# A change to a kernel

A Trainium2 kernel in raw Bass. Each change is traced through the code before it is run; then its result is given, and at the end why.

## The inputs

From the reference program:

~~~python
kernel_name = 'mk_flamingo_gated_d1_seqx_r4_434a43'
~~~

The reference program's inputs, by name, type and shape:

~~~text
x: float32 [2, 1024, 256]
ctx_1024: float32 [2, 64, 256]
mask_1x1xSxS2_fk1: float32 [1, 1, 1024, 64]
g_xattn: float32 [1]
g_ffn: float32 [1]
L0_xattn_Wq: float32 [256, 256]
L0_xattn_bq: float32 [256]
L0_xattn_Wk: float32 [256, 256]
L0_xattn_bk: float32 [256]
L0_xattn_Wv: float32 [256, 256]
L0_xattn_bv: float32 [256]
L0_xattn_Wo: float32 [256, 256]
L0_xattn_bo: float32 [256]
L0_ffn_W_fc: float32 [1024, 256]
L0_ffn_b_fc: float32 [1024]
L0_ffn_A_fc: float32 [16, 256]
L0_ffn_B_fc: float32 [1024, 16]
L0_ffn_W_proj: float32 [256, 1024]
L0_ffn_b_proj: float32 [256]
L0_ffn_A_proj: float32 [16, 1024]
L0_ffn_B_proj: float32 [256, 16]
~~~

## The kernel

This version passes the check below. Parts that the changes do not touch are left out, as marked.

~~~python
from contextlib import ExitStack
import concourse.bass as bass
from concourse import mybir
F32 = mybir.dt.float32
F32R = mybir.dt.float32r
BF16 = mybir.dt.bfloat16
ALU = mybir.AluOpType
ACT = mybir.ActivationFunctionType
AX_X = mybir.AxisListType.X
P = 128
NEG = -1000000000.0
EPS = 1e-5
QMAX = 127.0
ROUNDER = 1.5 * 2.0**23
LORA_SCALING = 2.0
EARLY = 2
EXP_AND_LN = "natural_log_exp_and_others"
SHIFT_BANKS = (5, 6)
DOWN_BANKS = (7, 4, 5, 6)
INPUT_BANKS = (7, 4)
UP_BANKS = (7, 4, 5, 6, 7, 4, 5, 6)
def bank_sequence(chunks):
    def scores(c, m):
        return [(("scores", c, m, r), r) for r in range(4)]
    def shifts(c, units):
        return [(("shiftT", c, u), SHIFT_BANKS[u % 2]) for u in units]
    def values(c, m):
        return [(("den", c, m), 2 * m), (("o", c, m), 2 * m + 1)]
    order = [("ctxT", 1), ("biasT", 0), (("first_xT", 0), 4), (("kT", 0), 2), (("first_xT", 1), 5), (("first_q", 0), 6),
             (("first_q", 1), 7), (("kT", 1), 4)]
# ... lines 31 to 33 left out
    for c in range(chunks):
        if c:
            order += shifts(c, range(8)) + values(c, 0) + values(c, 1)
            order += [(("down", c - 1, t), DOWN_BANKS[t]) for t in range(4)]
        order += [(("proj", c, pair), pair) for pair in range(2)]
        if c + 1 < chunks:
# ... lines 40 to 44 left out
        if c + 1 < chunks:
# ... lines 46 to 49 left out
            if c == 0:
                order += [("bprojT", 3)]
    return order + [(("down", chunks - 1, t), t) for t in range(4)]
def flamingo_block(nc, x, ctx, mask, g_xattn, g_ffn, Wq, bq, Wk, bk, Wv, bv, Wo, bo,
                   W_fc, b_fc, A_fc, B_fc, W_proj, b_proj, A_proj, B_proj, out):
    NB, S, D = x.shape
    KC = ctx.shape[1]
    DH = 16
    H = D // DH
    F = W_fc.shape[0]
    R = A_fc.shape[0]
    KD = D // P
    HH = H // KD
    PAIRS = HH // 2
    HP = P // 2
    FC = F // P
    T = 4
    N = T * P
    HALF = N // 2
    C = S // N
    CHUNKS = NB * C
    LAST = CHUNKS - 1
    UNITS = KD * PAIRS
    SCORE_SCALE = float(DH) ** -0.5
    assert D == 256 and KC == 64 and C == 2 and NB * KC == P and F == 1024 and UNITS == 8 and PAIRS == 4
    place, used = {}, [0] * 8
    for key, k in bank_sequence(CHUNKS):
        place[key] = (k, used[k])
        used[k] += 1
    def nth(chunk, per_chunk, k=0):
        return chunk * per_chunk + (k + 1)
    with ExitStack() as stack:
        def sb(name, shape, dt=F32):
            return stack.enter_context(nc.sbuf_tensor(name, shape, dt))
        def sem(name):
            return stack.enter_context(nc.semaphore(name))
# ... lines 86 to 93 left out
        BIASES = KD + KD + FC
# ... lines 95 to 106 left out
        A_HI, A_LO, DOWN = slice(D, D + R), slice(D + R, D + 2 * R), D + 2 * R
        wprojT = sb("wprojT", [P, FC, DOWN], F32R)
        wmax, wmax_all = sb("wmax", [P, 4]), sb("wmax_all", [P, 2])
        wscale, wscale_inv, lora_gain = sb("wscale", [P, 2]), sb("wscale_inv", [P, 2]), sb("lora_gain", [P, 2])
        ffn_gain = sb("ffn_gain", [P, 1])
        LR = 2 * 2 * 2 * R
        LOW = slice(LR // 2, LR)
        afc_sb = sb("afc_sb", [R, D])
        afcT = sb("afcT", [P, KD, 2, 2, 2, R], F32R)
        bfc_lora, bfc_parts = sb("bfc_lora", [P, FC, R]), sb("bfc_parts", [P, FC, 4, 2, R], F32R)
        bfcT = sb("bfcT", [LR, F], F32R)
        aproj_sb = sb("aproj_sb", [R, F])
        bproj_lora, bproj_parts = sb("bproj_lora", [P, KD, R]), sb("bproj_parts", [P, KD, 2, 2, 2, R], F32R)
        bprojT = sb("bprojT", [LR, D], F32R)
        x_front = sb("x_front", [P, 2, T, D])
        x_back = wproj_sb[:].rearrange("p k f -> p (k f)").rearrange("p (c t d) -> p c t d", c=2, t=T)
        x_sb = [x_front[:, 0], x_front[:, 1], x_back[:, 0], x_back[:, 1]]
        stats, moments = sb("stats", [P, 2, T, 6]), sb("moments", [P, 2, T, 2])
        var_eps, rstd = sb("var_eps", [P, 2, T]), sb("rstd", [P, 2, T])
        minus_mean, mean_off = sb("minus_mean", [P, T]), sb("mean_off", [P, T])
        normed = sb("normed", [P, 2, T, D])
        xnT = sb("xnT", [P, KD, N])
        qT = sb("qT", [P, KD, N])
        shifted = sb("shifted", [P, UNITS, T, 2, KC])
        row_max = sb("row_max", [P, UNITS, HH])
        probsT = sb("probsT", [P, KD, PAIRS, N])
        den_ln, den_guess = sb("den_ln", [P, N]), sb("den_guess", [P, N])
        oT = sb("oT", [P, KD, N])
        x2T_hi, x2T_lo = sb("x2T_hi", [P, KD, N], F32R), sb("x2T_lo", [P, KD, N], F32R)
        t1, t2 = sb("t1", [LR, N], F32R), sb("t2", [LR, N], F32R)
        t2_rows = sb("t2_rows", [P, 2, 4, 2 * R])
        h_hi, h_lo = sb("h_hi", [P, FC, N], F32R), sb("h_lo", [P, FC, N], F32R)
        wfc_int = normed[:, 1].rearrange("p t d -> p (t d)").bitcast(BF16).rearrange("p (f d) -> p f d", d=D)
        wproj_int = probsT[:, 1].rearrange("p j n -> p (j n)").bitcast(BF16)[:, 0:KD * F].rearrange("p (k f) -> p k f", f=F)
        wproj_halves = [wproj_sb[:, :, n * F // 2:(n + 1) * F // 2] for n in range(2)]
        wfc_halves = [wfc_sb[:, n * FC // 2:(n + 1) * FC // 2] for n in range(2)]
        ps = stack.enter_context(nc.psum_tensor("ps", [P, 8, 512], F32))
        bank_full = [sem(f"bank_full{k}") for k in range(8)]
        bank_free = [sem(f"bank_free{k}") for k in range(8)]
        ctx_loaded, k_loaded, v_loaded = sem("ctx_loaded"), sem("k_loaded"), sem("v_loaded")
        q_loaded, wo_loaded = sem("q_loaded"), sem("wo_loaded")
        bias_loaded, bv_loaded = sem("bias_loaded"), sem("bv_loaded")
        bo_loaded, bproj_loaded = sem("bo_loaded"), sem("bproj_loaded")
        mask_loaded, gates_loaded = sem("mask_loaded"), sem("gates_loaded")
        wfc_loaded, wproj_loaded = [sem(f"wfc_loaded{half}") for half in range(2)], sem("wproj_loaded")
        lora_a_loaded, lora_b_loaded, stored = sem("lora_a_loaded"), sem("lora_b_loaded"), sem("stored")
        x_loaded = [sem(f"x_loaded{c}") for c in range(CHUNKS)]
        x_half_loaded = [sem(f"x_half_loaded{half}") for half in range(2)]
        idents_zeroed, consts_ready, pair_ones_ready = sem("idents_zeroed"), sem("consts_ready"), sem("pair_ones_ready")
        v_zeroed, ctx_copied = sem("v_zeroed"), sem("ctx_copied")
        bias_ready, ctxT_ready, mask_ready = sem("bias_ready"), sem("ctxT_ready"), sem("mask_ready")
        gates_ready, rows_gated = sem("gates_ready"), sem("rows_gated")
        pair_rows_ready, k_blocks_ready = sem("pair_rows_ready"), sem("k_blocks_ready")
# ... lines 160 to 172 left out
        max_ready, shifted_ready = sem("max_ready"), sem("shifted_ready")
        den_ln_ready, den_guessed, den_fixed = sem("den_ln_ready"), sem("den_guessed"), sem("den_fixed")
        x_bo_ready, x2_b_ready = sem("x_bo_ready"), sem("x2_b_ready")
        x2hi_ready, t1hi_ready = sem("x2hi_ready"), sem("t1hi_ready")
# ... lines 177 to 179 left out
        def bank(key):
            return ps[:, place[key][0]]
        def freed(key):
            return bank_free[place[key][0]]
        def wait_full(engine, key):
            engine.wait_ge(bank_full[place[key][0]], place[key][1] + 1)
        def wait_read(engine, key):
            engine.wait_ge(bank_free[place[key][0]], place[key][1] + 1)
# ... lines 188 to 191 left out
        def _(sp):
# ... lines 193 to 215 left out
            for c in range(CHUNKS):
                for t in range(T):
                    wait_read(sp, ("down", c, t))
                    sp.dma_start(out_tiles[c * T + t], x_sb[c][:, t]).then_inc(stored, 16)
            sp.wait_ge(stored, 16 * T * CHUNKS)
        @block.gpsimd
        def _(pool):
# ... lines 223 to 239 left out
            def inverse_deviation(n, tiles, count):
                pool.wait_ge(moments_ready[n], count)
                nc.gpsimd.tensor_tensor(var_eps[:, n, tiles], moments[:, n, tiles, 1],
                                        epsilon[:].broadcast_to([P, tiles.stop - tiles.start]), ALU.add)\
                    .then_inc(var_eps_ready[n], 1)
                pool.wait_ge(var_eps_ready[n], count)
                nc.gpsimd.tensor_tensor(rstd[:, n, tiles], var_eps[:, n, tiles],
                                        minus_half[:].broadcast_to([P, tiles.stop - tiles.start]), ALU.pow)\
                    .then_inc(rstd_ready[n], 1)
            def mean_offsets(c):
                nc.gpsimd.tensor_scalar(minus_mean[:], moments[:, 0, :, 0], -1.0, 0.0, ALU.mult, ALU.add)\
                    .then_inc(minus_mean_ready, 1)
                pool.wait_ge(minus_mean_ready, c)
                pool.wait_ge(rstd_ready[0], c + 2)
                nc.gpsimd.tensor_tensor(mean_off[:], minus_mean[:], rstd[:, 0], ALU.mult).then_inc(mean_off_ready, 1)
            def bfc_split():
                pool.wait_ge(lora_b_loaded, 32)
                copies = bfc_lora[:].unsqueeze(2).broadcast_to([P, FC, 4, R])
                nc.gpsimd.tensor_scalar(bfc_parts[:, :, :, 0], copies, 1.0, 0.0, ALU.mult, ALU.add).then_inc(parts_high, 1)
                pool.wait_ge(parts_high, 1)
                nc.gpsimd.tensor_tensor(bfc_parts[:, :, :, 1], copies, bfc_parts[:, :, :, 0].bitcast(F32),
                                        ALU.subtract).then_inc(parts_ready, 1)
            def bproj_split():
                copies = bproj_lora[:].unsqueeze(2).unsqueeze(2).broadcast_to([P, KD, 2, 2, R])
                for g in range(2):
                    nc.gpsimd.tensor_scalar(bproj_parts[:, :, g, 0], copies[:, :, 0], 1.0, 0.0, ALU.mult, ALU.add)\
                        .then_inc(parts_high, 1)
                pool.wait_ge(parts_high, 3)
                for g in range(2):
                    nc.gpsimd.tensor_tensor(bproj_parts[:, :, g, 1], copies[:, :, 0],
                                            bproj_parts[:, :, g, 0].bitcast(F32), ALU.subtract).then_inc(parts_ready, 1)
            def shift(c, u):
                pool.wait_ge(max_ready, nth(c, UNITS, u))
                scores = shifted[:, u].rearrange("p t j k -> p (t j) k")
                nc.gpsimd.tensor_tensor(scores, scores, row_max[:, u].unsqueeze(2).broadcast_to([P, HH, KC]), ALU.subtract)\
                    .then_inc(shifted_ready, 1)
            def add_rows(c, rows, ready):
                for pair in range(2):
                    tiles = slice(2 * pair, 2 * pair + 2)
                    nc.gpsimd.tensor_tensor(x_sb[c][:, tiles], x_sb[c][:, tiles],
                                            rows[:].unsqueeze(1).broadcast_to([P, 2, D]), ALU.add).then_inc(ready, 1)
            def round_weights(n, half, w, rounded, clipped):
                pool.wait_ge(wscale_ready, n + 1)
                nc.gpsimd.tensor_scalar(w, w, wscale_inv[:, n:n + 1], ROUNDER, ALU.mult, ALU.add).then_inc(rounded, 1)
                pool.wait_ge(rounded, half + 1)
                nc.gpsimd.tensor_scalar(w, w, ROUNDER + QMAX, ROUNDER - QMAX - 1, ALU.min, ALU.max).then_inc(clipped, 1)
# ... lines 286 to 288 left out
            nc.gpsimd.tensor_scalar(ctx_twice[:], ctxT[:].unsqueeze(3).broadcast_to([P, KD, NB, 2, KC]), 1.0, 0.0,
                                    ALU.mult, ALU.add).then_inc(ctx_copied, 1)
            pool.wait_ge(mask_loaded, 16)
            nc.gpsimd.tensor_scalar(mask_neg[:], mask_neg[:], NEG, 0.0, ALU.mult, ALU.add).then_inc(mask_ready, 1)
            pool.wait_ge(rows_gated, 1)
            pool.wait_ge(normed_ready[0], T)
# ... lines 295 to 326 left out
        def _(act):
# ... lines 328 to 339 left out
            nc.scalar.activation(bk_cols, src[:, KD:2 * KD], ACT.Copy)
            nc.scalar.activation(bq_cols, src[:, 0:KD], ACT.Copy, scale=SCORE_SCALE)
            nc.scalar.activation(bfc_cols, src[:, 2 * KD:], ACT.Copy).then_inc(bias_ready, 1)
            act.wait_ge(bias_ready, 1)
# ... lines 344 to 346 left out
            def normed_transposed(c):
                for k in range(KD):
                    key = ("xT", c, k)
                    wait_full(act, key)
                    nc.scalar.activation(xnT[:, k], bank(key), ACT.Copy).then_inc(freed(key), 1)
            def first_normed_transposed(half):
                key = ("first_xT", half)
                wait_full(act, key)
                nc.scalar.activation(xnT[:, :, half * HALF:(half + 1) * HALF],
                                     bank(key).rearrange("p (k n) -> p k n", k=KD), ACT.Copy).then_inc(freed(key), 1)
            def queries_out(c, m):
                key = ("q", c, m)
                wait_full(act, key)
                nc.scalar.activation(qT[:, m], bank(key), ACT.Identity, bias=bq_cols[:, m:m + 1], scale=SCORE_SCALE)\
                    .then_inc(freed(key), 1)
            def first_queries_out(half):
                key = ("first_q", half)
                wait_full(act, key)
                nc.scalar.activation(qT[:, 0, half * HALF:(half + 1) * HALF], bank(key)[:, 0:HALF], ACT.Identity,
                                     bias=bq_cols[:, 0:1], scale=SCORE_SCALE).then_inc(freed(key), 1)
            def normalise_input(c, tiles):
                act.wait_ge(rstd_ready[0], c + 2)
                act.wait_ge(mean_off_ready, c)
                for t in tiles:
                    nc.scalar.activation(normed[:, 0, t], x_sb[c][:, t], ACT.Identity, bias=mean_off[:, t:t + 1],
                                         scale=rstd[:, 0, t:t + 1]).then_inc(normed_ready[0], 1)
            def exponentials(c, u):
                key = ("shiftT", c, u)
                wait_full(act, key)
                nc.scalar.activation(probsT[:, u // PAIRS, u % PAIRS], bank(key), ACT.Exp).then_inc(freed(key), 1)
            def guess_inverse(c, m):
                key = ("den", c, m)
                wait_full(act, key)
                nc.scalar.activation(den_ln[:], bank(key), ACT.Ln).then_inc(den_ln_ready, 1)
                act.wait_ge(den_ln_ready, nth(c, KD, m))
                if m == 1:
                    wait_read(act, ("den", c, 0))
                nc.scalar.activation(den_guess[:], den_ln[:], ACT.Exp, scale=-1.0).then_inc(den_guessed, 1)
            def copy_t2(c, t):
                act.wait_ge(down_summed, nth(c, T, t))
                nc.scalar.activation(t2_rows[:, t % 2], bank(("down", c, t))[:, D:DOWN].unsqueeze(1)
                                     .broadcast_to([P, 4, 2 * R]), ACT.Copy, scale=lora_gain[:, 1:2])\
                    .then_inc(t2_copied, 1)
            def t2_high(c, t):
                act.wait_ge(t2_turned, nth(c, T, t))
                nc.scalar.activation(t2[:, t * P:(t + 1) * P], bank(("down", c, t))[0:LR, DOWN:DOWN + P], ACT.Copy)\
                    .then_inc(t2hi_ready, 1)
            def unround_wfc(n):
                act.wait_ge(wfc_clipped, n + 1)
                nc.scalar.activation(wfc_int[:, n * FC // 2:(n + 1) * FC // 2], wfc_halves[n], ACT.Copy, bias=-ROUNDER)\
                    .then_inc(wfc_int_ready, 1)
            def unround_wproj(n):
                act.wait_ge(wproj_clipped, n + 1)
                nc.scalar.activation(wproj_int[:, :, n * F // 2:(n + 1) * F // 2], wproj_halves[n], ACT.Copy,
                                     bias=-ROUNDER).then_inc(wproj_int_ready, 1)
            def read_bfcT(n):
                key = ("bfcT", n)
                wait_full(act, key)
                nc.scalar.activation(bfcT[:, n * 512:(n + 1) * 512], bank(key)[0:LR], ACT.Copy).then_inc(freed(key), 1)
            def read_wfcT(n):
                key = ("wfcT", n)
                wait_full(act, key)
                nc.scalar.activation(wfcT[:, :, n * F // 2:(n + 1) * F // 2],
                                     bank(key).bitcast(BF16).rearrange("p (k f) -> p k f", k=KD), ACT.Copy)\
                    .then_inc(freed(key), 1)
            def read_wprojT(n):
                key = ("wprojT", n)
                wait_full(act, key)
                nc.scalar.activation(wprojT[:, n * FC // 2:(n + 1) * FC // 2, 0:D],
                                     bank(key).bitcast(BF16).rearrange("p (f d) -> p f d", d=D), ACT.Copy)\
                    .then_inc(freed(key), 1)
            def spread_a():
                wait_full(act, "aT")
                afc_columns = bank("aT")[:, 0:KD * R].rearrange("p (f r) -> p f r", r=R)\
                    .unsqueeze(2).broadcast_to([P, KD, 2, R])
                for g in range(2):
                    nc.scalar.activation(afcT[:, :, g, 0], afc_columns, ACT.Copy)
                nc.scalar.activation(wprojT[:, :, A_HI], bank("aT")[:, KD * R:(KD + FC) * R]
                                     .rearrange("p (f r) -> p f r", r=R), ACT.Copy).then_inc(aT_high, 1)
            def gate_row(row, n):
                act.wait_ge((bo_loaded, bproj_loaded)[n], 16)
                act.wait_ge(gates_ready, 1)
                nc.scalar.activation(row[:], row[:], ACT.Copy, scale=gates_tanh[:, n:n + 1]).then_inc(rows_gated, 1)
            def place_values():
                wait_full(act, "v")
# ... lines 432 to 438 left out
                act.sem_inc(freed("v"), 1)
            def gelu(c, f):
                key = ("up", c, f)
                wait_full(act, key)
                nc.scalar.activation(bank(key), bank(key), ACT.Gelu, bias=bfc_cols[:, f:f + 1], scale=wscale[:, 0:1])\
                    .then_inc(hidden_ready, 1)
            def hidden_high(c, f):
                act.wait_ge(hidden_ready, nth(c, FC, f))
                nc.scalar.activation(h_hi[:, f], bank(("up", c, f)), ACT.Copy).then_inc(h_hi_ready, 1)
            first_normed_transposed(0)
            act.wait_ge(gates_loaded, 32)
            nc.scalar.activation(gates_tanh[:], gates[:], ACT.Tanh).then_inc(gates_ready, 1)
            first_normed_transposed(1)
            first_queries_out(0)
            first_queries_out(1)
            act.preload_act_table_set(EXP_AND_LN)
            gate_row(bo_gated, 0)
            queries_out(0, 1)
            def attention_first():
                exponentials(0, 0)
                exponentials(0, 1)
                place_values()
                exponentials(0, 2)
                exponentials(0, 3)
                exponentials(0, 4)
                exponentials(0, 5)
                guess_inverse(0, 0)
                exponentials(0, 6)
                exponentials(0, 7)
                spread_a()
                unround_wfc(0)
                guess_inverse(0, 1)
                unround_wfc(1)
                read_wfcT(0)
                normalise_input(1, range(T))
                gate_row(bproj_gated, 1)
                normed_transposed(1)
                read_wfcT(1)
                queries_out(1, 0)
            def attention_start(c):
                exponentials(c, 0)
                exponentials(c, 1)
                exponentials(c, 2)
                if c == 1:
                    wait_full(act, "bprojT")
                    nc.scalar.activation(bprojT[:], bank("bprojT")[0:LR, 0:D], ACT.Copy).then_inc(freed("bprojT"), 1)
                copy_t2(c - 1, 0)
                exponentials(c, 3)
                exponentials(c, 4)
                exponentials(c, 5)
                copy_t2(c - 1, 1)
                guess_inverse(c, 0)
                t2_high(c - 1, 0)
                exponentials(c, 6)
                exponentials(c, 7)
                t2_high(c - 1, 1)
                guess_inverse(c, 1)
                act.preload_act_table(ACT.Gelu)
            def attention_body(c):
                attention_start(c)
                normalise_input(c + 1, range(T))
                copy_t2(c - 1, 2)
                t2_high(c - 1, 2)
                normed_transposed(c + 1)
                copy_t2(c - 1, 3)
                queries_out(c + 1, 0)
                t2_high(c - 1, 3)
            def attention_last(c):
                attention_start(c)
                copy_t2(c - 1, 2)
                t2_high(c - 1, 2)
                copy_t2(c - 1, 3)
                t2_high(c - 1, 3)
            for c in range(CHUNKS):
                if c == 0:
                    attention_first()
                elif c < LAST:
                    attention_body(c)
                else:
                    attention_last(c)
                for k in range(KD):
                    key = ("x2T", c, k)
# ... lines 521 to 531 left out
                if c == 0:
                    act.wait_ge(lora_gain_ready, 1)
                nc.scalar.activation(t1[:], bank(key)[0:LR], ACT.Copy, scale=lora_gain[:, 0:1]).then_inc(t1hi_ready, 1)
                if c == 0:
                    act.preload_act_table(ACT.Gelu)
# ... lines 537 to 542 left out
                if c < LAST:
                    act.preload_act_table_set(EXP_AND_LN)
            copy_t2(LAST, 0)
            for t in range(1, T):
                t2_high(LAST, t - 1)
                copy_t2(LAST, t)
            t2_high(LAST, T - 1)
        @block.vector
        def _(dve):
            def layernorm_stats(n, c, tiles):
                for t in tiles:
                    last = nc.vector.bn_stats(stats[:, n, t], x_sb[c][:, t])
                last.then_inc(stats_ready[n], 1)
            def layernorm_moments(n, tiles, count):
                dve.wait_ge(stats_ready[n], count)
                for t in tiles:
                    last = nc.vector.bn_aggr(moments[:, n, t], stats[:, n, t])
                last.then_inc(moments_ready[n], 1)
            def layernorm_apply(n, c, tiles, count):
                dve.wait_ge(rstd_ready[n], count)
                for t in tiles:
                    nc.vector.tensor_scalar(normed[:, n, t], x_sb[c][:, t], moments[:, n, t, 0:1], rstd[:, n, t:t + 1],
                                            ALU.subtract, ALU.mult).then_inc(normed_ready[n], 1)
            def keys_out(m):
                key = ("kT", m)
                wait_full(dve, key)
                for e, signal in enumerate((k_blocks_ready, freed(key))):
                    nc.vector.scalar_tensor_tensor(k_blocks[:, e, m],
                                                   bank(key)[:, e * KC:(e + 1) * KC].unsqueeze(1).broadcast_to([P, 2, KC]),
                                                   bk_cols[:, m:m + 1], pair_rows[:].unsqueeze(2).broadcast_to([P, 2, KC]),
                                                   ALU.add, ALU.mult).then_inc(signal, 1)
            def largest_wfc(half):
                dve.wait_ge(wfc_loaded[half], 16)
                nc.vector.tensor_reduce(wmax[:, half:half + 1], wfc_halves[half].rearrange("p f d -> p (f d)"), AX_X,
                                        ALU.max, apply_absolute_value=True).then_inc(wfc_max_ready, 1)
            def largest_wproj(half):
                dve.wait_ge(wproj_loaded, 16)
                nc.vector.tensor_reduce(wmax[:, 2 + half:3 + half], wproj_sb[:, half], AX_X, ALU.max,
                                        apply_absolute_value=True).then_inc(wproj_max_ready, 1)
            def weight_scale(n):
                key = ("wmaxT", n)
                wait_full(dve, key)
                nc.vector.tensor_reduce(wmax_all[:, n:n + 1], bank(key)[:, 0:2 * P], AX_X, ALU.max).then_inc(freed(key), 1)
                wait_read(dve, key)
                nc.vector.tensor_scalar(wscale[:, n:n + 1], wmax_all[:, n:n + 1], 1.0 / QMAX, None, ALU.mult)\
                    .then_inc(wmax_spread, 1)
                dve.wait_ge(wmax_spread, n + 1)
                nc.vector.reciprocal(wscale_inv[:, n:n + 1], wscale[:, n:n + 1]).then_inc(wscale_ready, 1)
                dve.wait_ge(wscale_ready, n + 1)
                nc.vector.tensor_scalar(lora_gain[:, n:n + 1], wscale_inv[:, n:n + 1], LORA_SCALING, None, ALU.mult)\
                    .then_inc(lora_gain_ready, 1)
            def low_a():
                dve.wait_ge(aT_high, 1)
                afc_columns = bank("aT")[:, 0:KD * R].rearrange("p (f r) -> p f r", r=R)\
                    .unsqueeze(2).broadcast_to([P, KD, 2, R])
                for g in range(2):
                    nc.vector.tensor_tensor(afcT[:, :, g, 1], afc_columns, afcT[:, :, g, 0].bitcast(F32), ALU.subtract)
                nc.vector.tensor_tensor(wprojT[:, :, A_LO], bank("aT")[:, KD * R:(KD + FC) * R]
                                        .rearrange("p (f r) -> p f r", r=R), wprojT[:, :, A_HI].bitcast(F32), ALU.subtract)\
                    .then_inc(aT_ready, 1)
                dve.wait_ge(aT_ready, 1)
                dve.sem_inc(freed("aT"), 1)
            def mask_scores(c, u):
                key = ("scores", c, u // PAIRS, u % PAIRS)
                wait_full(dve, key)
                if c:
                    wait_full(dve, ("shiftT", c - 1, u))
                tiles = slice(c % C * T, (c % C + 1) * T)
                nc.vector.tensor_tensor(shifted[:, u], bank(key).rearrange("p (t j k) -> p t j k", t=T, j=2),
                                        mask_neg[:, tiles].unsqueeze(2).broadcast_to([P, T, 2, KC]), ALU.add)\
                    .then_inc(freed(key), 1)
            def row_maxima(c, u):
                wait_read(dve, ("scores", c, u // PAIRS, u % PAIRS))
                nc.vector.tensor_reduce(row_max[:, u], shifted[:, u].rearrange("p t j k -> p (t j) k"), AX_X, ALU.max)\
                    .then_inc(max_ready, 1)
            def normalise(c, m):
                den, o = ("den", c, m), ("o", c, m)
                dve.wait_ge(den_guessed, nth(c, KD, m))
                nc.vector.tensor_tensor(bank(den), bank(den), den_guess[:], ALU.mult).then_inc(den_fixed, 1)
                wait_full(dve, o)
                nc.vector.scalar_tensor_tensor(oT[:, m], bank(o), -1.0, den_guess[:], ALU.mult, ALU.mult)\
                    .then_inc(freed(o), 1)
                dve.wait_ge(den_fixed, nth(c, KD, m))
                wait_read(dve, o)
                nc.vector.scalar_tensor_tensor(oT[:, m], bank(den), 2.0, oT[:, m], ALU.subtract, ALU.mult)\
                    .then_inc(freed(den), 1)
            def gated_attention(c, pair):
                key = ("proj", c, pair)
                tiles = slice(2 * pair, 2 * pair + 2)
                dve.wait_ge(x_bo_ready, nth(c, 2, pair))
                wait_full(dve, key)
                nc.vector.scalar_tensor_tensor(x_sb[c][:, tiles], bank(key).rearrange("p (t d) -> p t d", d=D),
                                               gates_tanh[:, 0:1], x_sb[c][:, tiles], ALU.mult, ALU.add)\
                    .then_inc(freed(key), 1)
            def split_normed_low(c):
                for k in range(KD):
                    key = ("x2T", c, k)
                    dve.wait_ge(x2hi_ready, nth(c, KD, k))
                    nc.vector.tensor_tensor(x2T_lo[:, k], bank(key), x2T_hi[:, k].bitcast(F32),
                                            ALU.subtract).then_inc(freed(key), 1)
            def split_lora1(c):
                key = ("lora1", c)
                dve.wait_ge(t1hi_ready, nth(c, 1))
                nc.vector.scalar_tensor_tensor(t1[LOW], bank(key)[LOW], lora_gain[LOW, 0:1], t1[LOW].bitcast(F32),
                                               ALU.mult, ALU.subtract).then_inc(freed(key), 1)
            def hidden_low(c, f):
                dve.wait_ge(h_hi_ready, nth(c, FC, f))
                key = ("up", c, f)
                nc.vector.tensor_tensor(h_lo[:, f], bank(key), h_hi[:, f].bitcast(F32), ALU.subtract)\
                    .then_inc(freed(key), 1)
            def t2_low(c, t):
                tile = slice(t * P, (t + 1) * P)
                dve.wait_ge(t2hi_ready, nth(c, T, t))
                nc.vector.tensor_tensor(t2[LOW, tile], bank(("down", c, t))[LOW, DOWN:DOWN + P], t2[LOW, tile].bitcast(F32),
                                        ALU.subtract).then_inc(t2lo_ready, 1)
            def gated_ffn(c, t):
                key = ("down", c, t)
                dve.wait_ge(x2_b_ready, nth(c, 2, t // 2))
                wait_full(dve, key)
                nc.vector.scalar_tensor_tensor(x_sb[c][:, t], bank(key)[:, 0:D], ffn_gain[:, 0:1],
                                               x_sb[c][:, t], ALU.mult, ALU.add).then_inc(freed(key), 1)
            nc.vector.memset(v_blocks[:], 0.0)
            nc.vector.memset(pair_ones[:], 0.0).then_inc(v_zeroed, 1)
            dve.wait_ge(v_zeroed, 1)
            nc.vector.memset(pair_ones[0:KC, 0:DH], 1.0)
            nc.vector.memset(pair_ones[KC:P, DH:2 * DH], 1.0).then_inc(pair_ones_ready, 1)
            for half in range(2):
                tiles = (2 * half, 2 * half + 1)
                dve.wait_ge(x_half_loaded[half], 16)
                layernorm_stats(0, 0, tiles)
                layernorm_moments(0, tiles, half + 1)
            for half in range(2):
                layernorm_apply(0, 0, (2 * half, 2 * half + 1), half + 1)
            dve.wait_ge(consts_ready, 1)
            nc.vector.tensor_tensor(pair_rows[:], quad_rows[:, 0:2], quad_rows[:, 2:4], ALU.add).then_inc(pair_rows_ready, 1)
            dve.wait_ge(pair_rows_ready, 1)
            dve.wait_ge(bias_ready, 1)
# ... lines 680 to 682 left out
            dve.wait_ge(mask_ready, 1)
            def attention_first():
                for m in range(KD):
                    for u in range(m * PAIRS, (m + 1) * PAIRS):
                        mask_scores(0, u)
                    for u in range(m * PAIRS, (m + 1) * PAIRS):
                        row_maxima(0, u)
                largest_wfc(1)
                largest_wproj(0)
                weight_scale(0)
                largest_wproj(1)
                normalise(0, 0)
                dve.wait_ge(x_loaded[1], 16)
                layernorm_stats(0, 1, range(T))
                layernorm_moments(0, range(T), 3)
                normalise(0, 1)
                low_a()
                weight_scale(1)
            def attention_start(c):
                row_maxima(c, 4)
                row_maxima(c, 5)
                row_maxima(c, 6)
                row_maxima(c, 7)
            def attention_body(c):
                attention_start(c)
                dve.wait_ge(x_loaded[c + 1], 16)
                layernorm_stats(0, c + 1, (0, 1))
                t2_low(c - 1, 0)
                normalise(c, 0)
                gated_ffn(c - 1, 0)
                t2_low(c - 1, 1)
                layernorm_stats(0, c + 1, (2, 3))
                layernorm_moments(0, range(T), 2 * c + 3)
                normalise(c, 1)
                gated_ffn(c - 1, 1)
            def attention_last(c):
                attention_start(c)
                t2_low(c - 1, 0)
                normalise(c, 0)
                gated_ffn(c - 1, 0)
                t2_low(c - 1, 1)
                normalise(c, 1)
                gated_ffn(c - 1, 1)
            def feed_forward(c):
                gated_attention(c, 0)
                wait_read(dve, ("proj", c, 0))
                layernorm_stats(1, c, (0, 1))
                gated_attention(c, 1)
                layernorm_moments(1, (0, 1), nth(c, 2, 0))
                wait_read(dve, ("proj", c, 1))
                layernorm_stats(1, c, (2, 3))
                layernorm_moments(1, (2, 3), nth(c, 2, 1))
                if c:
                    t2_low(c - 1, 2)
                if c == 0:
                    wait_full(dve, ("wfcT", 1))
                layernorm_apply(1, c, (0, 1), nth(c, 2, 0))
                layernorm_apply(1, c, (2, 3), nth(c, 2, 1))
                if c == 0:
                    nc.vector.tensor_scalar(ffn_gain[:], wscale[:, 1:2], gates_tanh[:, 1:2], None, ALU.mult)
                if c:
                    gated_ffn(c - 1, 2)
                if c:
                    t2_low(c - 1, 3)
                split_normed_low(c)
                if c:
                    gated_ffn(c - 1, 3)
                split_lora1(c)
                if c < LAST:
                    for u in range(PAIRS):
                        mask_scores(c + 1, u)
                for f in range(FC):
                    hidden_low(c, f)
                    if c < LAST and f < PAIRS:
                        row_maxima(c + 1, f)
                    elif c < LAST:
                        mask_scores(c + 1, f)
            for c in range(CHUNKS):
                if c == 0:
                    attention_first()
                elif c < LAST:
                    attention_body(c)
                else:
                    attention_last(c)
                feed_forward(c)
            t2_low(LAST, 0)
            for t in range(1, T):
                t2_low(LAST, t)
                gated_ffn(LAST, t - 1)
            gated_ffn(LAST, T - 1)
        @block.tensor
        def _(pe):
            claimed = [0] * 8
            def claim(key):
                k, prior = place[key]
                assert claimed[k] == prior, key
                claimed[k] += 1
                if prior:
                    pe.wait_ge(bank_free[k], prior)
                return bank(key)
            def done(instruction, key):
                instruction.then_inc(bank_full[place[key][0]], 1)
            def transpose_normed(name, n, c, tiles):
                for t in tiles:
                    pe.wait_ge(normed_ready[n], nth(c, T, t))
                    for k in range(KD):
                        dst = claim((name, c, k)) if t == 0 else bank((name, c, k))
                        last = nc.tensor.transpose(dst[:, t * P:(t + 1) * P], normed[:, n, t, k * P:(k + 1) * P], ident[:])
                        if t == T - 1:
                            done(last, (name, c, k))
            def queries(c, m):
                dst = claim(("q", c, m))
                for k in range(KD):
                    if c:
                        wait_read(pe, ("xT", c, k))
                    last = nc.tensor.matmul(dst, wq_sb[:, k, m * P:(m + 1) * P], xnT[:, k],
                                            start=(k == 0), stop=(k == KD - 1))
                done(last, ("q", c, m))
# ... lines 801 to 809 left out
            def first_queries(half):
                key = ("first_q", half)
                wait_read(pe, ("first_xT", half))
                dst = claim(key)
                for k in range(KD):
                    last = nc.tensor.matmul(dst[:, 0:HALF], wq_sb[:, k, 0:P], xnT[:, k, half * HALF:(half + 1) * HALF],
                                            start=(k == 0), stop=(k == KD - 1))
                done(last, key)
            def keys(m):
                dst = claim(("kT", m))
                for k in range(KD):
                    last = nc.tensor.matmul(dst[:, 0:P], wk_sb[:, k, m * P:(m + 1) * P],
                                            ctxT[:, k].rearrange("p b n -> p (b n)"),
                                            start=(k == 0), stop=(k == KD - 1))
                done(last, ("kT", m))
# ... lines 825 to 874 left out
            def transpose_a():
                pe.wait_ge(lora_a_loaded, 32)
                dst = claim("aT")
                for n, (a, blocks) in enumerate(((afc_sb, KD), (aproj_sb, FC))):
                    for f in range(blocks):
                        column = (n * KD + f) * R
                        last = nc.tensor.transpose(dst[:, column:column + R], a[:, f * P:(f + 1) * P], ident[0:R, 0:R])
                done(last, "aT")
            def transpose_bproj():
                pe.wait_ge(parts_ready, 3)
                dst = claim("bprojT")
                for k in range(KD):
                    last = nc.tensor.transpose(dst[0:LR, k * P:(k + 1) * P],
                                               bproj_parts[:, k].rearrange("p g b c r -> p (g b c r)").bitcast(F32),
                                               ident[:])
                done(last, "bprojT")
# ... lines 891 to 907 left out
            def transpose_shifted(c, u):
                pe.wait_ge(shifted_ready, nth(c, UNITS, u))
                key = ("shiftT", c, u)
                dst = claim(key)
                for t in range(T):
                    last = nc.tensor.transpose(dst[:, t * P:(t + 1) * P], shifted[:, u, t].rearrange("p j k -> p (j k)"),
                                               ident[:])
                done(last, key)
            def denominators(c, m):
                wait_read(pe, ("shiftT", c, m * PAIRS + PAIRS - 1))
                key = ("den", c, m)
                dst = claim(key)
                for j in range(PAIRS):
                    last = nc.tensor.matmul(dst[32 * j:32 * j + 32], pair_ones[:], probsT[:, m, j], start=True, stop=True)
                done(last, key)
            def weighted_values(c, m):
                key = ("o", c, m)
                dst = claim(key)
                for j in range(PAIRS):
                    last = nc.tensor.matmul(dst[32 * j:32 * j + 32],
                                            v_blocks[:, c // C, m * PAIRS + j].rearrange("p i d -> p (i d)"),
                                            probsT[:, m, j], start=True, stop=True)
                done(last, key)
            def project(c, m, pair):
                wait_read(pe, ("den", c, m))
                key = ("proj", c, pair)
                dst = claim(key) if m == 0 else bank(key)
                for t in (2 * pair, 2 * pair + 1):
                    last = nc.tensor.matmul(dst[:, t % 2 * D:(t % 2 + 1) * D], oT[:, m, t * P:(t + 1) * P], wo_sb[:, m],
                                            start=(m == 0 and t % 2 == 0), stop=(m == KD - 1), skip_group_check=True)
                if m == KD - 1:
                    done(last, key)
# ... lines 940 to 951 left out
            def up_high(c, f):
                if c == 0 and f in (0, FC // 2):
                    wait_read(pe, ("wfcT", f // (FC // 2)))
                dst = claim(("up", c, f))
                for k in range(KD):
                    pe.wait_ge(x2hi_ready, nth(c, KD, k))
                    nc.tensor.matmul(dst, wfcT[:, k, f * P:(f + 1) * P], x2T_hi[:, k], start=(k == 0), stop=False)
            def up_low(c, f):
                for k in range(KD):
                    nc.tensor.matmul(bank(("up", c, f)), wfcT[:, k, f * P:(f + 1) * P], x2T_lo[:, k],
                                     start=False, stop=False)
            def up_lora(c, f):
                if f == 0:
                    wait_read(pe, ("lora1", c))
                    if c == 0:
                        wait_read(pe, ("bfcT", 1))
                key = ("up", c, f)
                done(nc.tensor.matmul(bank(key), bfcT[:, f * P:(f + 1) * P], t1[:], start=False, stop=True), key)
            def down(c, t, half):
                key = ("down", c, t)
                dst = claim(key) if half == 0 else bank(key)
                for f in range(half * FC // 2, (half + 1) * FC // 2):
                    if t == 0:
                        wait_read(pe, ("up", c, f))
                    for n, h in enumerate((h_hi, h_lo)):
                        last = nc.tensor.matmul(dst[:, 0:DOWN], h[:, f, t * P:(t + 1) * P], wprojT[:, f],
                                                start=(f == 0 and n == 0), stop=(f == FC - 1 and n == 1),
                                                skip_group_check=True)
                if half:
                    last.then_inc(down_summed, 1)
            def turn_t2(c, t):
                pe.wait_ge(t2_copied, nth(c, T, t))
                nc.tensor.matmul(bank(("down", c, t))[:, DOWN:DOWN + P],
                                 t2_rows[:, t % 2].rearrange("p q r -> p (q r)"), ident[:], is_transpose=True,
                                 start=False, stop=True, skip_group_check=True).then_inc(t2_turned, 1)
            def finish_down(c, t):
                pe.wait_ge(t2hi_ready, nth(c, T, t))
                pe.wait_ge(t2lo_ready, nth(c, T, t))
                key = ("down", c, t)
                done(nc.tensor.matmul(bank(key)[:, 0:D], t2[:, t * P:(t + 1) * P], bprojT[:],
                                      start=False, stop=True, skip_group_check=True), key)
            def idle_matmuls(count):
                zeros = v_blocks[:, 0].rearrange("p j i d -> p (j i d)").bitcast(BF16)
                for _ in range(count):
                    nc.tensor.matmul(ps[:, 7, 0:256], zeros[:, 0:P], zeros[:, 0:256], start=True, stop=True)
# ... lines 997 to 1041 left out
            def attention_first():
# ... lines 1043 to 1055 left out
                spread_wmax(0)
                denominators(0, 0)
                pe.wait_ge(v_blocks_ready, 2 * NB)
                weighted_values(0, 0)
                transpose_shifted(0, 6)
                transpose_shifted(0, 7)
                denominators(0, 1)
                spread_wmax(1)
                weighted_values(0, 1)
                pe.wait_ge(wo_loaded, 16)
                transpose_wfc(0)
                for pair in range(2):
                    project(0, 0, pair)
                for pair in range(2):
                    project(0, 1, pair)
                transpose_wfc(1)
                transpose_normed("xT", 0, 1, range(T))
                queries(1, 0)
            def attention_start(c):
                if c == 1:
                    wait_read(pe, ("wprojT", 0))
                    pe.wait_ge(aT_ready, 1)
                down(c - 1, 0, 0)
                down(c - 1, 1, 0)
                transpose_shifted(c, 0)
                transpose_shifted(c, 1)
                if c == 1:
                    wait_read(pe, ("wprojT", 1))
                down(c - 1, 0, 1)
                if c == 1:
                    transpose_bproj()
                transpose_shifted(c, 2)
                transpose_shifted(c, 3)
                down(c - 1, 1, 1)
                transpose_shifted(c, 4)
                turn_t2(c - 1, 0)
                transpose_shifted(c, 5)
                denominators(c, 0)
                transpose_shifted(c, 6)
                weighted_values(c, 0)
                transpose_shifted(c, 7)
                if c == 1:
                    wait_read(pe, "bprojT")
                finish_down(c - 1, 0)
                turn_t2(c - 1, 1)
            def attention_body(c):
                attention_start(c)
                denominators(c, 1)
                weighted_values(c, 1)
                finish_down(c - 1, 1)
                for pair in range(2):
                    project(c, 0, pair)
                down(c - 1, 2, 0)
                for pair in range(2):
                    project(c, 1, pair)
                transpose_normed("xT", 0, c + 1, range(T))
                down(c - 1, 2, 1)
                down(c - 1, 3, 0)
                turn_t2(c - 1, 2)
                down(c - 1, 3, 1)
                finish_down(c - 1, 2)
                queries(c + 1, 0)
                turn_t2(c - 1, 3)
            def attention_last(c):
                attention_start(c)
                denominators(c, 1)
                weighted_values(c, 1)
                finish_down(c - 1, 1)
                for pair in range(2):
                    project(c, 0, pair)
                down(c - 1, 2, 0)
                for pair in range(2):
                    project(c, 1, pair)
                down(c - 1, 2, 1)
                down(c - 1, 3, 0)
                turn_t2(c - 1, 2)
                down(c - 1, 3, 1)
                finish_down(c - 1, 2)
                turn_t2(c - 1, 3)
            for c in range(CHUNKS):
                if c == 0:
                    attention_first()
                elif c < LAST:
                    attention_body(c)
                else:
                    attention_last(c)
                transpose_normed("x2T", 1, c, range(2))
                transpose_normed("x2T", 1, c, range(2, T))
                if c == 0:
                    transpose_bfc(0)
                    transpose_bfc(1)
                if c < LAST:
                    queries(c + 1, 1)
                if c:
                    finish_down(c - 1, 3)
                up(c)
            for t in range(T):
                down(LAST, t, 0)
            for t in range(T):
                down(LAST, t, 1)
                if t:
                    turn_t2(LAST, t - 1)
                if t > 1:
                    finish_down(LAST, t - 2)
            turn_t2(LAST, T - 1)
            finish_down(LAST, T - 2)
            finish_down(LAST, T - 1)
_INS = ["x", "ctx_1024", "mask_1x1xSxS2_fk1", "g_xattn", "g_ffn",
        "L0_xattn_Wq", "L0_xattn_bq", "L0_xattn_Wk", "L0_xattn_bk", "L0_xattn_Wv", "L0_xattn_bv",
        "L0_xattn_Wo", "L0_xattn_bo", "L0_ffn_W_fc", "L0_ffn_b_fc", "L0_ffn_A_fc", "L0_ffn_B_fc",
        "L0_ffn_W_proj", "L0_ffn_b_proj", "L0_ffn_A_proj", "L0_ffn_B_proj"]
def kernel(**inputs):
# ... lines 1168 to 1172 left out
    for name in _INS:
        a = np.ascontiguousarray(inputs[name])
        arrays[f"in_{name}"] = a
        args.append(nc.dram_tensor(f"in_{name}", a.shape, mybir.dt.from_np(a.dtype), kind="ExternalInput").ap())
    shape = arrays["in_x"].shape
    out = nc.dram_tensor("out_0", shape, F32, kind="ExternalOutput").ap()
# ... lines 1179 to 1182 left out
~~~

## The check

Each version is built for the chip and then run in the instruction-level simulator with its race detector on. The run must end, and the outputs must be finite and agree with the reference within bounds. A version can fail by a data race, a semaphore race, a deadlock, NaN or inf, wrong values, a read of memory that it has not written, or a refusal by the build. The simulator fills memory that was never written with NaN and refuses most reads of bytes that still belong to an earlier tile.

## Change 1, to the kernel above

~~~diff
--- before.py
+++ after.py
@@ -130,7 +130,7 @@
         shifted = sb("shifted", [P, UNITS, T, 2, KC])
         row_max = sb("row_max", [P, UNITS, HH])
         probsT = sb("probsT", [P, KD, PAIRS, N])
-        den_ln, den_guess = sb("den_ln", [P, N]), sb("den_guess", [P, N])
+        den_ln, den_guess = sb("den_ln", [P, N]), sb("den_guess", [P, KD, N])
         oT = sb("oT", [P, KD, N])
         x2T_hi, x2T_lo = sb("x2T_hi", [P, KD, N], F32R), sb("x2T_lo", [P, KD, N], F32R)
         t1, t2 = sb("t1", [LR, N], F32R), sb("t2", [LR, N], F32R)
@@ -374,14 +374,13 @@
                 key = ("shiftT", c, u)
                 wait_full(act, key)
                 nc.scalar.activation(probsT[:, u // PAIRS, u % PAIRS], bank(key), ACT.Exp).then_inc(freed(key), 1)
-            def guess_inverse(c, m):
+            def log_denominators(c, m):
                 key = ("den", c, m)
                 wait_full(act, key)
                 nc.scalar.activation(den_ln[:], bank(key), ACT.Ln).then_inc(den_ln_ready, 1)
+            def guess_inverse(c, m):
                 act.wait_ge(den_ln_ready, nth(c, KD, m))
-                if m == 1:
-                    wait_read(act, ("den", c, 0))
-                nc.scalar.activation(den_guess[:], den_ln[:], ACT.Exp, scale=-1.0).then_inc(den_guessed, 1)
+                nc.scalar.activation(den_guess[:, m], den_ln[:], ACT.Exp, scale=-1.0).then_inc(den_guessed, 1)
             def copy_t2(c, t):
                 act.wait_ge(down_summed, nth(c, T, t))
                 nc.scalar.activation(t2_rows[:, t % 2], bank(("down", c, t))[:, D:DOWN].unsqueeze(1)
@@ -462,11 +461,13 @@
                 exponentials(0, 3)
                 exponentials(0, 4)
                 exponentials(0, 5)
+                log_denominators(0, 0)
                 guess_inverse(0, 0)
                 exponentials(0, 6)
                 exponentials(0, 7)
                 spread_a()
                 unround_wfc(0)
+                log_denominators(0, 1)
                 guess_inverse(0, 1)
                 unround_wfc(1)
                 read_wfcT(0)
@@ -484,14 +485,16 @@
                     nc.scalar.activation(bprojT[:], bank("bprojT")[0:LR, 0:D], ACT.Copy).then_inc(freed("bprojT"), 1)
                 copy_t2(c - 1, 0)
                 exponentials(c, 3)
+                copy_t2(c - 1, 1)
+                t2_high(c - 1, 0)
                 exponentials(c, 4)
                 exponentials(c, 5)
-                copy_t2(c - 1, 1)
-                guess_inverse(c, 0)
-                t2_high(c - 1, 0)
+                t2_high(c - 1, 1)
+                log_denominators(c, 0)
                 exponentials(c, 6)
                 exponentials(c, 7)
-                t2_high(c - 1, 1)
+                guess_inverse(c, 0)
+                log_denominators(c, 1)
                 guess_inverse(c, 1)
                 act.preload_act_table(ACT.Gelu)
             def attention_body(c):
@@ -618,9 +621,9 @@
             def normalise(c, m):
                 den, o = ("den", c, m), ("o", c, m)
                 dve.wait_ge(den_guessed, nth(c, KD, m))
-                nc.vector.tensor_tensor(bank(den), bank(den), den_guess[:], ALU.mult).then_inc(den_fixed, 1)
+                nc.vector.tensor_tensor(bank(den), bank(den), den_guess[:, m], ALU.mult).then_inc(den_fixed, 1)
                 wait_full(dve, o)
-                nc.vector.scalar_tensor_tensor(oT[:, m], bank(o), -1.0, den_guess[:], ALU.mult, ALU.mult)\
+                nc.vector.scalar_tensor_tensor(oT[:, m], bank(o), -1.0, den_guess[:, m], ALU.mult, ALU.mult)\
                     .then_inc(freed(o), 1)
                 dve.wait_ge(den_fixed, nth(c, KD, m))
                 wait_read(dve, o)
@@ -706,22 +709,21 @@
             def attention_body(c):
                 attention_start(c)
                 dve.wait_ge(x_loaded[c + 1], 16)
-                layernorm_stats(0, c + 1, (0, 1))
+                layernorm_stats(0, c + 1, range(T))
+                layernorm_moments(0, range(T), 2 * c + 3)
                 t2_low(c - 1, 0)
+                t2_low(c - 1, 1)
                 normalise(c, 0)
+                normalise(c, 1)
                 gated_ffn(c - 1, 0)
-                t2_low(c - 1, 1)
-                layernorm_stats(0, c + 1, (2, 3))
-                layernorm_moments(0, range(T), 2 * c + 3)
-                normalise(c, 1)
                 gated_ffn(c - 1, 1)
             def attention_last(c):
                 attention_start(c)
                 t2_low(c - 1, 0)
+                t2_low(c - 1, 1)
                 normalise(c, 0)
+                normalise(c, 1)
                 gated_ffn(c - 1, 0)
-                t2_low(c - 1, 1)
-                normalise(c, 1)
                 gated_ffn(c - 1, 1)
             def feed_forward(c):
                 gated_attention(c, 0)
@@ -1087,29 +1089,29 @@
                 transpose_shifted(c, 2)
                 transpose_shifted(c, 3)
                 down(c - 1, 1, 1)
+                turn_t2(c - 1, 0)
                 transpose_shifted(c, 4)
-                turn_t2(c - 1, 0)
                 transpose_shifted(c, 5)
+                turn_t2(c - 1, 1)
                 denominators(c, 0)
                 transpose_shifted(c, 6)
+                transpose_shifted(c, 7)
                 weighted_values(c, 0)
-                transpose_shifted(c, 7)
                 if c == 1:
                     wait_read(pe, "bprojT")
                 finish_down(c - 1, 0)
-                turn_t2(c - 1, 1)
-            def attention_body(c):
-                attention_start(c)
                 denominators(c, 1)
                 weighted_values(c, 1)
                 finish_down(c - 1, 1)
+            def attention_body(c):
+                attention_start(c)
+                down(c - 1, 2, 0)
                 for pair in range(2):
                     project(c, 0, pair)
-                down(c - 1, 2, 0)
                 for pair in range(2):
                     project(c, 1, pair)
+                down(c - 1, 2, 1)
                 transpose_normed("xT", 0, c + 1, range(T))
-                down(c - 1, 2, 1)
                 down(c - 1, 3, 0)
                 turn_t2(c - 1, 2)
                 down(c - 1, 3, 1)
@@ -1118,14 +1120,11 @@
                 turn_t2(c - 1, 3)
             def attention_last(c):
                 attention_start(c)
-                denominators(c, 1)
-                weighted_values(c, 1)
-                finish_down(c - 1, 1)
                 for pair in range(2):
                     project(c, 0, pair)
-                down(c - 1, 2, 0)
                 for pair in range(2):
                     project(c, 1, pair)
+                down(c - 1, 2, 0)
                 down(c - 1, 2, 1)
                 down(c - 1, 3, 0)
                 turn_t2(c - 1, 2)
~~~

### Trace

1. The diff, hunk by hunk.
- `den_guess` grows from `[P, N]` to `[P, KD, N]`, which is 2 KiB more per partition.
- ACT: `guess_inverse` is split into `log_denominators` (Ln into `den_ln`, increments `den_ln_ready`) and `guess_inverse` (Exp into `den_guess[:, m]`). The `wait_read(act, ("den", c, 0))` is removed.
- ACT `attention_first`: the two halves are called back to back.
- ACT `attention_start`: `copy_t2(c-1, 1)`, `t2_high` 0 and 1, the logs and the guesses move.
- DVE `normalise` reads `den_guess[:, m]`.
- DVE `attention_body`: the two `layernorm_stats` calls become one over `range(T)`. The moments call, `t2_low`, `normalise` and `gated_ffn` are regrouped. `attention_last` is regrouped likewise.
- PE `attention_start`: `turn_t2` 0 and 1, `transpose_shifted(c, 7)`, `denominators(c, 1)`, `weighted_values(c, 1)` and `finish_down(c-1, 1)` move.
- PE body and last: `down(c-1, 2, ...)` and `project` are reordered.

2. Constants. `NB * KC == P` with `KC == 64` gives NB = 2. With C = 2, CHUNKS = 4 and LAST = 3. `attention_body` runs for c = 1 and c = 2.

3. Bank claims on PE. Do the moved claims still match `place`? For c = 1 the shifts use banks 5 and 6, den/o use 0, 1, 2, 3, and down uses 7, 4, 5, 6. `down(0, 2, 0)` claims bank 5 after shift units 0, 2, 4, 6, as before. `project` claims banks 0 and 1 after den and o of m = 0. The exchange of `down(c-1, 2, 0)` with `project` concerns different banks, so each bank's printed order is unchanged. The left-out part of `bank_sequence` is not needed for this exchange.

4. ACT against PE in `attention_start(1)`. Is there a cycle?
- `copy_t2(0, 1)` needs `down_summed` at 2, given by `down(0, 1, 1)` after shift 3. Shift 3 claims bank 6 once `exponentials(1, 1)` has freed it, and that is earlier on ACT.
- `t2_high(0, 0)` needs `turn_t2(0, 0)`, which needs `t2_copied` at 1, also earlier.
- `exponentials(1, 4)` needs shift 4, whose bank 5 is freed by unit 2.
- `t2_high(0, 1)` needs `turn_t2(0, 1)`, after shift 5, whose bank 6 is freed by unit 3. Unit 3 precedes `copy_t2(0, 1)`.
- `log_denominators(1, 0)` needs `denominators(1, 0)`, which waits on unit 3.

No cycle between these two engines up to this point.

5. `den_guess`. Does the removed `wait_read` leave a write over live data? Within a chunk, m = 0 and m = 1 now have separate halves. Across chunks, `normalise(c-1, m)` frees den only after its last instruction. `project` waits for that before the next chunk's denominators, and ACT waits for them full. This closes.

6. `den_ln` is still single. In `attention_start`, `guess_inverse(c, 0)` reads it and the next activation, Ln for m = 1, writes it, with no completion wait for the read. The Trainium skill's PSUM page calls the ScalarE queue strict FIFO, but FIFO alone does not state completion of the read. Whether this pair is reached at c = 1 is taken up in step 9.

7. DVE statistics. Does the merged call keep the count? The helper loops and then does `last.then_inc(stats_ready[n], 1)`, so it gives one increment per call, not per tile. `layernorm_moments` does `dve.wait_ge(stats_ready[n], count)`. For n = 0:
- The preamble calls `layernorm_stats(0, 0, tiles)` for two halves, reaching 1 and 2; the waits are `half + 1` = 1, 2.
- `attention_first` calls `layernorm_stats(0, 1, range(T))`, reaching 3; the wait is 3.
- Before the change, body c = 1 made two calls, reaching 5; the wait `2 * c + 3` is 5. Body c = 2 reached 7; the wait is 7. The old counts fit.
- After the change, body c = 1 makes one call, reaching 4; the wait is still `2 * c + 3` = 5.
- Body c = 2 would reach 5 against a wait of 7.

8. Can another increment supply the fifth? Calls with n = 1 in `feed_forward` use `stats_ready[1]`. The only printed increment of `stats_ready[0]` is inside this helper. The next n = 0 call sits in body c = 2, behind the blocked wait on the same in-order DVE stream. A few DVE lines before `mask_ready` are left out, but they are unchanged. The passing waits at 1, 2, 3, 5, 7 already match the printed increments, so nothing printed suggests a spare one.

9. Consequences at c = 1. DVE stops before `t2_low(0, 0)`, so `t2lo_ready` stays 0. PE reaches `finish_down(0, 0)` and blocks on `pe.wait_ge(t2lo_ready, nth(c, T, t))` = 1. `denominators(1, 1)` stands after it and is never issued. ACT does exponentials 6 and 7 and `guess_inverse(1, 0)`, then blocks in `log_denominators(1, 1)` on bank 2. The `den_ln` overwrite of step 6 is therefore never executed. SP waits for `("down", 0, 0)` to be read, which needs `gated_ffn(0, 0)` on DVE, so no store follows.

10. Remaining places, briefly. For c = 0, ACT issues the same instructions in the same order as before, apart from the dropped wait, and `den_guess[:, 1]` is separate from `[:, 0]`; this closes. The `t2_rows` slots 0 and 1 are written by copies 0 and 1, so the earlier `copy_t2(0, 1)` does not touch what `turn_t2(0, 0)` reads. `den_guess[:, m]` is `[P, 512]`, the same shape as the bank operand, and legal. `attention_last` makes no stats call.

11. Weighing. The count mismatch in step 7 is met on every schedule at the first `attention_body`. The `den_ln` question lies behind it and is unreachable. The forecast is that DVE waits for ever for `stats_ready[0]` to reach 5 while it stands at 4, with PE, ACT and SP held behind it: a hang.

Verdict before the run: it deadlocks (chance of passing: 2 in 100).

### Result

The version deadlocked.

~~~text
DeadlockException: Deadlock detected!
simulate(): machine quiescent with 21 timeline(s) still parked — deadlock:
  core 0 I-1853: parked on SemWait { wait: SyncWait { sync_type: semaphore, id: 194, ant_name: Some("t2lo_ready"), wait_mode: sem_ge_imm, wait_value: Some(1), wait_reg: None }, receive_overhead_ns: 29 }
  core 0 I-221: parked on SemWait { wait: SyncWait { sync_type: semaphore, id: 169, ant_name: Some("moments_ready0"), wait_mode: sem_ge_imm, wait_value: Some(4), wait_reg: None }, receive_overhead_ns: 35 }
  core 0 I-487: parked on SemWait { wait: SyncWait { sync_type: semaphore, id: 102, ant_name: Some("bank_full2"), wait_mode: sem_ge_imm, wait_value: Some(8), wait_reg: None }, receive_overhead_ns: 8 }
  core 0 I-74: parked on SemWait { wait: SyncWait { sync_type: semaphore, id: 115, ant_name: Some("bank_free7"), wait_mode: sem_ge_imm, wait_value: Some(6), wait_reg: None }, receive_overhead_ns: 0 }
[cut]
~~~

## Trying a fix

Step 7 found it: `stats_ready[0]` stands at 4 where `2 * c + 3` asks 5. The printed waits, `moments_ready0` at 4, `t2lo_ready` at 1, `bank_full2` at 8 and `bank_free7` at 6, are downstream; the message is cut before any `stats_ready` line. One merged call per chunk needs `c + 3`.

~~~diff
--- before.py
+++ after.py
@@ -711,5 +711,5 @@
                 dve.wait_ge(x_loaded[c + 1], 16)
                 layernorm_stats(0, c + 1, range(T))
-                layernorm_moments(0, range(T), 2 * c + 3)
+                layernorm_moments(0, range(T), c + 3)
                 t2_low(c - 1, 0)
                 t2_low(c - 1, 1)
~~~

The waits become 4 and 5 for c = 1 and 2, exactly the increments issued, and `moments_ready[0]` still rises once per call. The single `den_ln` of step 6 now becomes reachable: Ln for m = 1 directly follows the Exp that reads m = 0. In an in-order queue that write should follow the read, but the race detector may ask for a wait. No space or semaphore is added, so passing is likely. Chance of passing: 80 in 100.

The patched version failed with a data race.

~~~text
RaceCondition: Single-core race (core 0)
WRITE(den_ln) without proper synchronization with prior op READ(den_ln) which is Activation instruction #89, but this WRITE is only synchronized with Activation instructions through #88.
Prior Instruction I-485 : ACT Activation wait:S[den_ln_ready]>=3 out=[dt.float32@den_guess_set:[[1024, 128], [1, 512]]] in=[dt.float32@den_ln_set:[[512, 128], [1, 512]], 0, -1, 0] func=ActivationFunctionType.Exp  update:S[den_guessed]++1
[cut]
~~~

### A second try, on top of the first

The first fault is gone: the c = 1 waits pass, and the one it hid now shows, the `den_ln` pair left open in step 6. The message names I-485, an Exp reading `den_ln` after `den_ln_ready` reached 3, which is `guess_inverse(1, 0)`. It is instruction #89, while the offending write is synchronized only through #88. The change put `log_denominators(c, 1)` directly after that Exp. Its only wait is for bank 2, and `denominators(c, 1)` depends on `exponentials(c, 7)`, issued before the Exp. Before the change the Exp preceded units 6 and 7, so the same bank wait covered it. The Exp raises `den_guessed` to 3, which is `nth(1, KD)`. Waiting for that before the m = 1 Ln orders the pair and needs no second `den_ln`; for m = 0 the bank wait still covers the previous chunk.

~~~diff
--- before.py
+++ after.py
@@ -378,4 +378,6 @@
                 key = ("den", c, m)
                 wait_full(act, key)
+                if m == 1:
+                    act.wait_ge(den_guessed, nth(c, KD))
                 nc.scalar.activation(den_ln[:], bank(key), ACT.Ln).then_inc(den_ln_ready, 1)
             def guess_inverse(c, m):
~~~

The wait asks 1, 3, 5 and 7 for the four chunks, each count supplied by the m = 0 Exp earlier in the same ACT stream, so it cannot add a cycle. The next increment of `den_guessed` comes after the wait, so it cannot race it. Nothing is allocated. Later chunks and the regrouped tail have not yet run; a further hidden fault there is the main risk, though the traced orders close. Chance of passing: 87 in 100.

The patched version passed the check.

The run confirms that both faults are gone in the simulator; the patched version was not run on a chip. The patch cures them and keeps the regrouping. It makes the m = 1 Ln wait until the m = 0 Exp has completed; for c = 0 the wait is redundant, since `exponentials(0, 6)` and `exponentials(0, 7)` still stand between. A `den_ln` half per m, as for `den_guess`, would be another place to mend.

## Why change 1 failed

The first rule comes from the code: the count awaited must reach the call whose results are read and may not exceed the calls made before the wait in the same stream, because `last.then_inc(stats_ready[n], 1)` stands after the loop. Before change 1, two calls per body matched `2 * c + 3`; with one call, `c + 3` does. A chip would hang too, since the semaphore never reaches 5 there either.

The second rule comes from the race detector: a compute instruction's write over a buffer that an earlier compute instruction of the same engine reads has to be ordered after that read by a wait, directly or through other engines, or by an explicit drain. Place in the ACT stream did not satisfy it.

The trace in hindsight. The forecast was right. Step 7 decided it, step 8 excluded another source of the increment, and step 9 followed the block to PE and ACT.

The doubt of step 6 was well placed: with the count mended, the second run reached that pair and reported it. Step 6 left out what had protected the pair, the chain from `exponentials(c, 7)` through `denominators(c, 1)` to the bank wait; comparing the two ACT orders would have shown it broken. The deciding findings did not rest on left-out lines, though step 8 allowed for the few hidden DVE lines.

To carry over. When calls to a helper that increments a semaphore once per call are merged or split, recount the increments and recompute every wait formula on that semaphore for the first and later trips. When a reader of a buffer, its next writer, or an instruction whose completion ordered the two is moved, check that some wait still orders the write after the read.
